# A change to a kernel

A Trainium2 kernel in raw Bass. Each change is traced through the code before it is run; then its result is given, and at the end why.

## The inputs

From the reference program:

~~~python
kernel_name = 'mk_gnn_resnorm_d1_gnn_r8_ba2033'
_drawn_inputs = setup_inputs
def setup_inputs(seed: int=0):
    np.random.seed(seed)
    _w = jnp.asarray
    def _rec_inputs():
        import jax
        import jax.numpy as jnp
        _gk = jax.random.key(seed)
        x = -0.000202 + 1 * jax.random.normal(jax.random.fold_in(_gk, 1), (6250, 128), jnp.float32)
        _s = jax.random.randint(jax.random.fold_in(_gk, 2), (100000,), 0, 6250, jnp.int32)
        _d = jax.random.randint(jax.random.fold_in(_gk, 3), (100000,), 0, 6250, jnp.int32)
        _loop = jnp.arange(6250, dtype=jnp.int32)
        src = jnp.concatenate([_s, _d, _loop])
        dst = jnp.concatenate([_d, _s, _loop])
        _o = jnp.argsort(dst, stable=True)
        src = src[_o]
        dst = dst[_o]
        edge_type_8 = jax.random.randint(jax.random.fold_in(_gk, 12), (206250,), 0, 8, jnp.int32)
        return (x, src, dst, edge_type_8)
    x, src, dst, edge_type_8 = _rec_inputs()
    def _L0_gnn_setup():
        import jax, jax.numpy as jnp
        import numpy as np
        N_NODES = 6250
        N_EDGES = 80000
        D_FEAT = 128
        NUM_RELS = 8
        EPS = 0.0
        key = jax.random.key(seed)
        k_feat, k_w, k_et, k_src, k_dst = jax.random.split(key, 5)
        feat = jax.random.normal(k_feat, (N_NODES, D_FEAT), dtype=jnp.float32)
        W = jax.random.normal(k_w, (NUM_RELS, D_FEAT, D_FEAT), dtype=jnp.float32) * 0.05
        etypes = jax.random.randint(k_et, (N_EDGES,), 0, NUM_RELS, dtype=jnp.int32)
        src = jax.random.randint(k_src, (N_EDGES,), 0, N_NODES, dtype=jnp.int32)
        dst = jax.random.randint(k_dst, (N_EDGES,), 0, N_NODES, dtype=jnp.int32)
        return {'feat': feat, 'W': W, 'etypes': etypes, 'src': src, 'dst': dst}
    _L0_gnn_all = _L0_gnn_setup()
    _L0_gnn_in = {k: v for k, v in _L0_gnn_all.items() if k in ('W',)}
    del _L0_gnn_all
    return {'x': x, 'src': src, 'dst': dst, 'edge_type_8': edge_type_8, 'L0_gnn_W': _L0_gnn_in['W']}
def setup_inputs(seed=0):
    import zlib
    import numpy as np
    out = dict(_drawn_inputs(seed))
    spreads = {}
    factors = {}
    for name, (base, spread) in spreads.items():
        noise = np.random.default_rng([zlib.crc32(name.encode()), seed]).standard_normal(out[name].shape)
        drawn = base * np.exp(spread * noise) if base else spread * noise
        out[name] = jnp.asarray(drawn.astype(out[name].dtype))
    for name, factor in factors.items():
        out[name] = (out[name] * factor).astype(out[name].dtype)
    return out
~~~

## The kernel

This version passes the check below. Parts that the changes do not touch are left out, as marked.

~~~python
import concourse.bass as bass
from concourse import mybir
from contextlib import ExitStack
FP32 = mybir.dt.float32
BF16 = mybir.dt.bfloat16
I32 = mybir.dt.int32
I16 = mybir.dt.int16
ALU = mybir.AluOpType
ACT = mybir.ActivationFunctionType
AX = mybir.AxisListType
EPS = 1e-5
P = 128
CH = 4
GE = CH * P
WIN = 24
SLOTS = 8
TURN = 16
QUART = 4
PARTS = 3
BANK = 512
PAD_DST = 32767
def build(nc, x, src, dst, etype, W, out):
    N, D = x.shape
    E = src.shape[0]
    R = W.shape[0]
    KEYS = WIN * R
    GROUPS = -(-E // GE)
    BLOCKS = -(-GROUPS // P)
    FULL = E // GE - (BLOCKS - 1) * P
    TAIL = E - (E // GE) * GE
    TURNS = GROUPS // (TURN + 1)
    DENSE = TURNS
    GATHERED = GROUPS - DENSE
    REST = GATHERED - TURNS * TURN
    ROUNDS = GATHERED // SLOTS
    assert REST == 3 * QUART and GATHERED - ROUNDS * SLOTS == QUART and TAIL > 0
    NODE_WINS = -(-N // BANK)
    ACC = NODE_WINS * BANK
    TILES = -(-N // P)
    LAST = N - (TILES - 1) * P
    PER = BANK // D
    BATCHES = -(-TILES // PER)
    SPLITS = 7
    ST = TILES // SPLITS
    assert ACC >= N + WIN and ST * SPLITS == TILES
    KEY_END = R * N
    assert (PAD_DST - N) * R > KEY_END and PAD_DST >= ACC
    CUTS = [0, 13, 25, 37, TILES]
    PIECES = len(CUTS) - 1
    WIDE = max(b - a for a, b in zip(CUTS, CUTS[1:]))
    SLOT_PIECES = [[n] for n in range(14)] + [[14, 15], []]
    ctx = ExitStack()
    with ctx:
        def sb(name, shape, dt=FP32):
            return ctx.enter_context(nc.sbuf_tensor(name, shape, dt))
        def ps(name):
            return ctx.enter_context(nc.psum_tensor(name, [P, BANK], FP32))
        def sem(name):
            return ctx.enter_context(nc.semaphore(name))
        acc = sb("acc", [D, ACC])
# ... lines 61 to 66 left out
        COLS = BLOCKS * P * CH
# ... lines 68 to 75 left out
        key_t = sb("key_t", [P, COLS])
        typ_t = sb("typ_t", [P, COLS], I16)
        dst_t = sb("dst_t", [P, COLS], I16)
        bases = sb("bases", [1, GROUPS], I32)
        W_sb = sb("W_sb", [D, R, D])
        x_parts = sb("x_parts", [P, TILES, PARTS, D], BF16)
        iota = sb("iota", [P, R * P])
# ... lines 83 to 87 left out
        ones = sb("ones", [P, 1])
        src_slot = sb("src_slot", [P, SLOTS + 1, CH], I32)
        rows = sb("rows", [P, SLOTS, CH, D])
        rows_d = sb("rows_d", [P, CH, D])
        src_b = sb("src_b", [P, 2, P], I32)
        node1h = sb("node1h", [P, 2, WIDE, P], BF16)
        onehot = sb("onehot", [P, QUART + 1, CH, KEYS])
        z_sb = sb("z_sb", [D, 2, R, QUART + 1, WIN])
        far_key = sb("far_key", [P, GE])
        lowest = sb("lowest", [P, BLOCKS])
        highest = sb("highest", [P, BLOCKS])
        low_high = sb("low_high", [P, 2])
        far = sb("far", [P, 1])
        flag = sb("flag", [1, 1], I32)
# ... lines 102 to 108 left out
        p_const = ps("p_const")
        key_iota = p_const[:, 0:KEYS]
        tile_nodes = p_const[:, BANK // 2:BANK // 2 + TILES]
        p_flag = p_const[0:1, BANK - 1:BANK]
        p_turn = [ps("p_turn0"), ps("p_turn1")]
        p_z = [ps("p_z0"), ps("p_z1")]
        p_zd = ps("p_zd")[:, 0:KEYS]
        p_h = [ps("p_h0"), ps("p_h1")]
        p_y = [p_turn[0], p_turn[1], p_z[0], p_z[1]]
        src_in = [sem(f"src_in{b}") for b in range(BLOCKS)]
        dst_typ_in = [sem(f"dst_typ_in{b}") for b in range(BLOCKS)]
        bases_in = sem("bases_in")
# ... lines 121 to 126 left out
        const_in_psum = sem("const_in_psum")
# ... lines 128 to 133 left out
        turned_out = sem("turned_out")
        far_parts = sem("far_parts")
        far_counted = sem("far_counted")
        far_summed = sem("far_summed")
        flag_ready = sem("flag_ready")
# ... lines 139 to 149 left out
        z_ready = sem("z_ready")
        z_copied = sem("z_copied")
        h_ready = sem("h_ready")
        added = sem("added")
# ... lines 154 to 175 left out
        stored = [sem(f"stored{i}") for i in range(4)]
        def is0(k):
            return isinstance(k, int) and k == 0
        def pos(k, s):
            return s if is0(k) else k * (TURN + 1) + (s - 1 + (s >= QUART))
        def pos_d(k):
            return k * (TURN + 1) + (QUART - 1)
        def through(k, q):
            return k * (TURN + 1) + QUART * (q + 1)
        def two_back(k, q):
            return (k, q - 2) if q >= 2 else (k - 1, q + 2)
        def n_stores(i, upto):
            n = 0
            for b in range(i, upto, 4):
                t0, t1 = b * PER, min(TILES, (b + 1) * PER)
                whole = min(t1, N // P)
                n += (whole > t0) + (whole < t1)
            return n
        block = ctx.enter_context(nc.Block())
        @block.sync
        def _(sp):
            def load(dram, into, b, done):
                n = P if b < BLOCKS - 1 else FULL
                e0 = b * P * GE
                sp.dma_start(into[0:n, b, :], dram[e0:e0 + n * GE].rearrange("(g e) -> g e", e=GE)).then_inc(done, 16)
                if b == BLOCKS - 1:
                    sp.dma_start(into[n:n + 1, b, 0:TAIL],
                                 dram[e0 + n * GE:E].rearrange("(g e) -> g e", g=1)).then_inc(done, 16)
            load(src, src_raw, 0, src_in[0])
            load(dst, dst_raw, 0, dst_typ_in[0])
            load(etype, typ_raw, 0, dst_typ_in[0])
            sp.wait_ge(pads_set, 3)
            for b in range(1, BLOCKS):
                load(src, src_raw, b, src_in[b])
                load(dst, dst_raw, b, dst_typ_in[b])
                load(etype, typ_raw, b, dst_typ_in[b])
            sp.dma_start(bases[0:1, 0:GROUPS - 1],
                         dst[0:(GROUPS - 1) * GE].rearrange("(o g e) -> o g e", o=1, e=GE)[:, :, 0],
                         allow_slow_non_contiguous=True).then_inc(bases_in, 16)
            sp.dma_start(bases[0:1, GROUPS - 1:GROUPS],
                         dst[(GROUPS - 1) * GE:(GROUPS - 1) * GE + 1].rearrange("(o g) -> o g", o=1)).then_inc(bases_in, 16)
            sp.dma_start(W_sb[:, :, :], W.rearrange("r i o -> i r o")).then_inc(w_in, 16)
            sp.wait_ge(x_pad, 1)
            sp.dma_start(x_f[:, 0:TILES - 1, :],
                         x[0:(TILES - 1) * P, :].rearrange("(t p) d -> p t d", p=P)).then_inc(x_in, 16)
            sp.dma_start(x_f[0:LAST, TILES - 1, :], x[(TILES - 1) * P:N, :]).then_inc(x_in, 16)
            def spread_src(k):
                for j in range(CH):
                    if not (isinstance(k, int) and j < 2):
                        sp.wait_ge(node1h_ready, (k - 1) * (CH * PIECES) + (j - 1) * PIECES)
                    sp.dma_start(src_b[:, j % 2, :],
                                 src[bass.ds(k * GE + j * P, P)].rearrange("(o e) -> o e", o=1).to_broadcast([P, P])
                                 ).then_inc(src_b_in[j % 2], 16)
# ... lines 229 to 243 left out
        def _(pool):
# ... lines 245 to 252 left out
            def gather(into, slot, done):
                for j in range(CH):
                    pool.indirect_dma_start(into[:, j, :], None, x[:, :],
                                            bass.IndirectOffsetOnAxis(ap=src_slot[:, slot, j:j + 1], axis=0)).then_inc(done, 16)
            pool.wait_ge(turned_out, 1)
            for s in range(SLOTS):
                pool.wait_ge(idx_ready[s], 1)
                gather(rows[:, s, :, :], s, landed[s])
            gather(rows_d, SLOTS, landed_d)
            with pool.Fori(2, ROUNDS + 1) as k:
                for s in range(SLOTS):
                    pool.wait_ge(turned_out, 1)
                    pool.wait_ge(idx_ready[s], k)
                    gather(rows[:, s, :, :], s, landed[s])
            for s in range(QUART):
                pool.wait_ge(idx_ready[s], ROUNDS + 1)
                gather(rows[:, s, :, :], s, landed[s])
            pool.wait_ge(flag_ready, 1)
            with pool.If(pool.value_load(flag[0:1, 0:1]) > 0):
                with pool.Fori(1, GROUPS + 1) as g1:
                    pool.wait_ge(turned_out, 1)
                    pool.wait_ge(st_idx, g1)
                    gather(rows[:, 0, :, :], 0, st_landed)
        @block.scalar
        def _(act):
            for b in range(BLOCKS):
                act.wait_ge(src_in[b], 16 if b < BLOCKS - 1 else 32)
                nc.scalar.copy(src_f[:, b, :], src_raw[:, b, :]).then_inc(src_cast, 1)
                for q, table in enumerate((src_t, key_t, typ_t, dst_t)):
                    n = 4 * b + q
                    act.wait_ge(turned, n + 1)
                    nc.scalar.copy(table[:, b * GE:(b + 1) * GE].rearrange("p (g j) -> p g j", j=CH),
                                   p_turn[n % 2][:, :].rearrange("p (j g) -> p g j", j=CH)).then_inc(turned_out, 1)
                    if n == 0:
                        act.wait_ge(turned_out, 1)
                        nc.scalar.copy(src_slot[:, SLOTS, :], src_t[:, 0:CH])
                        for s in range(SLOTS):
                            nc.scalar.copy(src_slot[:, s, :], src_t[:, (DENSE + s) * CH:(DENSE + s + 1) * CH]
                                           ).then_inc(idx_ready[s], 1)
                        act.wait_ge(iota_ready, 4)
                        nc.scalar.copy(key_iota, iota[:, 0:KEYS]).then_inc(const_in_psum, 1)
                        nc.scalar.copy(tile_nodes, nodes_of[:, :]).then_inc(const_in_psum, 1)
            def quarter(k, q, refill=True, n=QUART):
                for i in range(n):
                    s = q * QUART + i
                    act.wait_ge(z_ready, pos(k, s) + 1)
                    if i == 0 and not (is0(k) and q < 2):
                        act.wait_ge(h_ready, 4 * k + (q - 1))
                    nc.scalar.copy(z_sb[:, q % 2, :, i, :],
                                   p_z[s % 2][:, 0:KEYS].rearrange("p (d r) -> p r d", r=R)).then_inc(z_copied, 1)
                    if refill:
                        g = k * TURN + (DENSE + s + SLOTS)
                        nc.scalar.copy(src_slot[:, s % SLOTS, :], src_t[:, bass.ds(g * CH, CH)]
                                       ).then_inc(idx_ready[s % SLOTS], 1)
                    if is0(k):
                        split(s)
                if q == 0 and not is0(k):
                    act.wait_ge(z_ready, pos_d(k) + 1)
                    nc.scalar.copy(z_sb[:, 0, :, QUART, :],
                                   p_zd.rearrange("p (d r) -> p r d", r=R)).then_inc(z_copied, 1)
            def split(s):
                i = s - 4
                if 0 <= i < SPLITS:
                    act.wait_ge(x_in, 32)
                    nc.scalar.copy(x_parts[:, i * ST:(i + 1) * ST, 0, :], x_f[:, i * ST:(i + 1) * ST, :]).then_inc(x_hi, 1)
                i = s - 5
                if 0 <= i < SPLITS:
                    act.wait_ge(x_less_hi, i + 1)
                    nc.scalar.copy(x_parts[:, i * ST:(i + 1) * ST, 1, :], x_f[:, i * ST:(i + 1) * ST, :]).then_inc(x_mid, 1)
            for q in range(4):
                quarter(0, q)
            with act.Fori(1, TURNS) as k:
                for q in range(4):
                    quarter(k, q)
            quarter(TURNS, 0)
            quarter(TURNS, 1, refill=False)
            quarter(TURNS, 2, refill=False)
            act.wait_ge(far_summed, 1)
            nc.scalar.copy(flag[0:1, 0:1], p_flag).then_inc(flag_ready, 1)
            act.wait_ge(flag_ready, 1)
            with act.If(act.value_load(flag[0:1, 0:1]) > 0):
                def stray_group(g):
                    if not isinstance(g, int):
                        act.wait_ge(st_z_ready, g * CH)
                    nc.scalar.copy(src_slot[:, 0, :], src_t[:, bass.ds(g * CH, CH)]).then_inc(st_idx, 1)
                    for j in range(CH):
                        act.wait_ge(st_z_ready, g * CH + (j + 1))
                        for h in range(2):
                            last = nc.scalar.copy(st_z[:, 4 * h:4 * h + 4, :],
                                                  p_turn[h][:, :].rearrange("p (r e) -> p r e", e=P))
                        last.then_inc(st_z_copied, 1)
                        act.wait_ge(st_m_ready, g * CH + (j + 1))
                        nc.scalar.copy(st_msg[:, j, :], p_z[0][:, 0:D]).then_inc(st_m_copied, 1)
# ... lines 346 to 348 left out
            def deviations(b):
                t0, t1 = b * PER, min(TILES, (b + 1) * PER)
                n = min(P, N - t0 * P)
                act.wait_ge(aggregated, t1)
                nc.scalar.activation(std[0:n, t0:t1], mean_var[0:n, t0:t1, 1], ACT.Sqrt,
                                     bias=eps[0:n, 0:1], scale=1.0).then_inc(std_known, 1)
# ... lines 355 to 369 left out
        def _(dve):
# ... lines 371 to 388 left out
            def look_for_strays():
                for b in range(BLOCKS):
                    if b >= 1:
                        dve.wait_ge(far_parts, 3 * b)
                    nc.vector.scalar_tensor_tensor(far_key[:, :], key_f[:, b, :], float(KEY_END), key_f[:, b, :],
                                                   ALU.is_lt, ALU.mult).then_inc(far_parts, 1)
                    nc.vector.tensor_reduce(lowest[:, b:b + 1], key_f[:, b, :], AX.X, ALU.min).then_inc(far_parts, 1)
                    dve.wait_ge(far_parts, 3 * b + 2)
                    nc.vector.tensor_reduce(highest[:, b:b + 1], far_key[:, :], AX.X, ALU.max).then_inc(far_parts, 1)
                dve.wait_ge(far_parts, 3 * BLOCKS)
                nc.vector.tensor_reduce(low_high[:, 0:1], lowest[:, :], AX.X, ALU.min).then_inc(far_parts, 1)
                nc.vector.tensor_reduce(low_high[:, 1:2], highest[:, :], AX.X, ALU.max).then_inc(far_parts, 1)
                dve.wait_ge(far_parts, 3 * BLOCKS + 2)
                nc.vector.tensor_scalar(far[:, :], low_high[:, 0:1], 0.0, None, ALU.is_lt).then_inc(far_parts, 1)
                dve.wait_ge(far_parts, 3 * BLOCKS + 3)
                nc.vector.scalar_tensor_tensor(far[:, :], low_high[:, 1:2], float(KEYS), far[:, :],
                                               ALU.is_ge, ALU.add).then_inc(far_counted, 1)
            def build_onehot(g, i):
                kt = key_t[:, bass.ds(g * CH, CH)]
                nc.vector.tensor_tensor(onehot[:, i, :, :], key_iota.unsqueeze(1).to_broadcast([P, CH, KEYS]),
                                        kt.unsqueeze(2).to_broadcast([P, CH, KEYS]), ALU.is_equal).then_inc(onehot_ready, 1)
            def add_window(g, at, quarter_n, half, i, first=False):
                base = dve.value_load(bases[0:1, bass.ds(g, 1)], min_val=0, max_val=N - 1)
                if not first:
                    dve.wait_ge(added, at)
                dve.wait_ge(h_ready, quarter_n + 1)
                window = acc[:, bass.ds(base, WIN)]
                nc.vector.tensor_tensor(window, window, p_h[half][:, i * WIN:(i + 1) * WIN], ALU.add).then_inc(added, 1)
            def add_quarter(k, q):
                for i in range(QUART):
                    s = q * QUART + i
                    add_window(k * TURN + (DENSE + s), pos(k, s), 4 * k + q, q % 2, i, is0(k) and s == 0)
                if q == 0 and not is0(k):
                    add_window(k - 1, pos_d(k), 4 * k, 0, QUART)
            def compare_nodes(k, n):
                j, c = n // PIECES, n % PIECES
                t0, t1 = CUTS[c], CUTS[c + 1]
                if c == 0:
                    dve.wait_ge(src_b_in[j % 2], ((k - 1) * 2 + (j // 2 + 1)) * 16)
                dve.wait_ge(node1h_used, k * (CH * PIECES) + (n - 1))
                nc.vector.tensor_tensor(node1h[:, n % 2, 0:t1 - t0, :],
                                        src_b[:, j % 2, :].unsqueeze(1).to_broadcast([P, t1 - t0, P]),
                                        tile_nodes[:, t0:t1].unsqueeze(2).to_broadcast([P, t1 - t0, P]),
                                        ALU.is_equal).then_inc(node1h_ready, 1)
            def build_rows(k, j):
                dve.wait_ge(node1h_used, k * (CH * PIECES) + (j + 1) * PIECES)
                dve.wait_ge(z_ready, pos_d(k) + 1)
                nc.vector.tensor_reduce(rows_d[:, j, :], p_turn[j % 2][:, 0:PARTS * D].rearrange("p (a d) -> p d a", a=PARTS),
                                        AX.X, ALU.add).then_inc(rows_built, 1)
            def quarter(k, q, dense=True, n=QUART):
                for i in range(n):
                    s = q * QUART + i
                    if not (is0(k) and q == 0):
                        before = pos(k, s - QUART) if q else pos(k - 1, s + TURN - QUART)
                        dve.wait_ge(z_ready, before + 1)
                    build_onehot(k * TURN + (DENSE + s), i)
                    if is0(k):
                        split(s)
                    elif dense:
                        for piece in SLOT_PIECES[s]:
                            compare_nodes(k, piece)
                        if q >= 1 and i == 1:
                            build_rows(k, q - 1)
                if q == 0 and not is0(k):
                    dve.wait_ge(z_ready, pos_d(k - 1) + 1)
                    build_onehot(k - 1, QUART)
                if not (is0(k) and q < 2):
                    add_quarter(*two_back(k, q))
            def split(s):
                i = s - 8
                if 0 <= i < SPLITS:
                    dve.wait_ge(x_hi, i + 1)
                    piece = x_f[:, i * ST:(i + 1) * ST, :]
                    nc.vector.tensor_tensor(piece, piece, x_parts[:, i * ST:(i + 1) * ST, 0, :], ALU.subtract).then_inc(x_less_hi, 1)
                i = s - 9
                if 0 <= i < SPLITS:
                    dve.wait_ge(x_mid, i + 1)
                    nc.vector.tensor_tensor(x_parts[:, i * ST:(i + 1) * ST, 2, :], x_f[:, i * ST:(i + 1) * ST, :],
                                            x_parts[:, i * ST:(i + 1) * ST, 1, :], ALU.subtract).then_inc(x_split, 1)
            dve.wait_ge(turned_out, 2)
            dve.wait_ge(const_in_psum, 2)
            quarter(0, 0)
            look_for_strays()
            dve.wait_ge(turned_out, 4 * BLOCKS)
            dve.wait_ge(far_counted, 1)
            nc.vector.memset(x_f[:, TILES - 1, :], 0.0).then_inc(x_pad, 1)
            nc.vector.memset(acc[:, :], 0.0).then_inc(acc_zero, 1)
            dve.wait_ge(acc_zero, 3)
            dve.wait_ge(bases_in, 32)
            for q in range(1, 4):
                quarter(0, q)
            dve.wait_ge(added, through(0, 1))
            for b in range(BATCHES):
                n = min(PER, TILES - b * PER) * P
                if b < BATCHES - 1:
# ... lines 484 to 491 left out
                    last_add.then_inc(rows_built, CH)
            dve.wait_ge(res_added, BATCHES - 1)
            dve.wait_ge(rows_built, CH)
            with dve.Fori(1, TURNS) as k:
                for q in range(4):
                    quarter(k, q)
                build_rows(k, CH - 1)
            for q in range(3):
                quarter(TURNS, q, dense=False)
            add_quarter(TURNS, 1)
            add_quarter(TURNS, 2)
            dve.wait_ge(added, GROUPS)
            dve.wait_ge(flag_ready, 1)
            with dve.If(dve.value_load(flag[0:1, 0:1]) > 0):
                nc.vector.tensor_scalar(outside, key_t[:, :], 0.0, None, ALU.is_lt).then_inc(st_keyed, 1)
                nc.vector.tensor_scalar(stray, typ_t[:, :], float(P), pid1[:, 0:1], ALU.mult, ALU.add).then_inc(st_keyed, 1)
                dve.wait_ge(st_keyed, 2)
                nc.vector.scalar_tensor_tensor(outside, key_t[:, :], float(KEYS), outside,
                                               ALU.is_ge, ALU.add).then_inc(st_keyed, 1)
                dve.wait_ge(st_keyed, 3)
                nc.vector.tensor_tensor(stray, stray, outside, ALU.mult).then_inc(st_keyed, 1)
                dve.wait_ge(st_keyed, 4)
                nc.vector.tensor_scalar(stray, stray, -1.0, None, ALU.add).then_inc(st_keyed, 1)
                dve.wait_ge(st_keyed, 5)
                def stray_group(g):
                    first = isinstance(g, int)
                    for j in range(CH):
                        if not (first and j == 0):
                            dve.wait_ge(st_z_ready, g * CH + j)
                        nc.vector.tensor_tensor(st_key1h, iota[:, :],
                                                stray[:, bass.ds(g * CH + j, 1)].to_broadcast([P, R * P]),
                                                ALU.is_equal).then_inc(st_onehot, 1)
                    if not first:
                        dve.wait_ge(st_added, g * NODE_WINS)
                        dve.wait_ge(st_dstep, g * NODE_WINS)
                    nc.vector.tensor_copy(st_dst[:, :], dst_t[:, bass.ds(g * CH, CH)]).then_inc(st_keyed, 1)
                    with dve.Fori(0, NODE_WINS) as w:
                        n = g * NODE_WINS + w
                        dve.wait_ge(st_keyed, g + 6)
                        nc.vector.tensor_tensor(st_dst1h,
                                                iota[:, 0:BANK].unsqueeze(1).to_broadcast([P, CH, BANK]),
                                                st_dst[:, :].unsqueeze(2).to_broadcast([P, CH, BANK]),
                                                ALU.is_equal).then_inc(st_win, 1)
                        dve.wait_ge(st_win, n + 1)
                        nc.vector.tensor_scalar(st_dst[:, :], st_dst[:, :], float(-BANK), None,
                                                ALU.add).then_inc(st_dstep, 1)
                        dve.wait_ge(st_dstep, n + 1)
                        dve.wait_ge(st_sum, n + 1)
                        nodes = acc[:, bass.ds(w * BANK, BANK)]
                        nc.vector.tensor_tensor(nodes, nodes, p_z[1][:, :], ALU.add).then_inc(st_added, 1)
# ... lines 542 to 555 left out
            def finish(b):
                t0, t1 = b * PER, min(TILES, (b + 1) * PER)
                n = min(P, N - t0 * P)
                dve.wait_ge(std_known, b + 1)
                nc.vector.reciprocal(rstd[0:n, t0:t1], std[0:n, t0:t1]).then_inc(rstd_known, 1)
                dve.wait_ge(rstd_known, b + 1)
                nc.vector.scalar_tensor_tensor(shift[0:n, t0:t1], mean_var[0:n, t0:t1, 0], -1.0, rstd[0:n, t0:t1],
                                               ALU.mult, ALU.mult).then_inc(norm_known, 1)
# ... lines 564 to 569 left out
        def _(pe):
            pe.wait_ge(ident_ready, 2)
            for b in range(BLOCKS):
                for q, listed in enumerate((src_f, key_f, typ_f, dst_f)):
# ... lines 574 to 580 left out
                    for j in range(CH):
                        last = nc.tensor.transpose(p_turn[n % 2][:, j * P:(j + 1) * P], listed[:, b, j * P:(j + 1) * P],
                                                   ident[:, :])
                    last.then_inc(turned, 1)
            def sums(k, s):
                at = pos(k, s)
                pe.wait_ge(landed[s % SLOTS], (k * 2 + (s // SLOTS + 1)) * (16 * CH))
                pe.wait_ge(onehot_ready, at + 1)
                if not (is0(k) and s < 2):
                    pe.wait_ge(z_copied, (pos(k, s - 2) if s >= 2 else pos(k - 1, s + TURN - 2)) + 1)
                for j in range(CH):
                    last = nc.tensor.matmul(p_z[s % 2][:, 0:KEYS], rows[:, s % SLOTS, j, :], onehot[:, s % QUART, j, :],
                                            start=(j == 0), stop=(j == CH - 1))
                last.then_inc(z_ready, 1)
            def sums_dense(k):
                pe.wait_ge(landed_d, 16 * CH)
                pe.wait_ge(rows_built, k * CH)
                pe.wait_ge(onehot_ready, pos_d(k) + 1)
                pe.wait_ge(z_copied, pos_d(k - 1) + 1)
                for j in range(CH):
                    last = nc.tensor.matmul(p_zd, rows_d[:, j, :], onehot[:, QUART, j, :],
                                            start=(j == 0), stop=(j == CH - 1))
                last.then_inc(z_ready, 1)
            def products(k, q):
                n = QUART + (q == 0 and not is0(k))
                pe.wait_ge(z_copied, through(k, q))
                if not (is0(k) and q < 2):
                    pe.wait_ge(added, through(*two_back(k, q)))
                for r in range(R):
                    last = nc.tensor.matmul(p_h[q % 2][:, 0:n * WIN], W_sb[:, r, :],
                                            z_sb[:, q % 2, r, 0:n, :].rearrange("p i d -> p (i d)"),
                                            start=(r == 0), stop=(r == R - 1))
                last.then_inc(h_ready, 1)
            def dense_piece(k, n):
                j, c = n // PIECES, n % PIECES
                at = (k - 1) * (CH * PIECES) + n
                pe.wait_ge(node1h_ready, at + 1)
                if c == 0:
                    if j < 2:
                        pe.wait_ge(res_added, BATCHES - 1)
                    pe.wait_ge(rows_built, k * CH + (j - 1))
                for t in range(CUTS[c], CUTS[c + 1]):
                    last = nc.tensor.matmul(p_turn[j % 2][:, 0:PARTS * D], node1h[:, n % 2, t - CUTS[c], :],
                                            x_parts[:, t, :, :].rearrange("p a d -> p (a d)"),
                                            start=(t == 0), stop=(t == TILES - 1))
                last.then_inc(node1h_used, 1)
            def turn(k, quarters=4, dense=True):
                for q in range(quarters):
                    for s in range(q * QUART, (q + 1) * QUART):
                        sums(k, s)
                        if s == QUART - 1 and not is0(k):
                            sums_dense(k)
                        if dense and not is0(k):
                            for piece in SLOT_PIECES[s]:
                                dense_piece(k, piece)
                    if q >= 1:
                        products(k, q - 1)
                    elif not is0(k):
                        products(k - 1, 3)
            pe.wait_ge(w_in, 16)
            turn(0)
            pe.wait_ge(x_split, SPLITS)
            for b in range(BATCHES):
                if b >= 2:
                    pe.wait_ge(res_added, b - 1)
                for i in range(min(PER, TILES - b * PER)):
# ... lines 647 to 649 left out
                if b < BATCHES - 1:
                    last.then_inc(res_ready, 1)
                else:
                    last.then_inc(node1h_used, CH * PIECES)
            with pe.Fori(1, TURNS) as k:
                turn(k)
            turn(TURNS, quarters=3, dense=False)
            products(TURNS, 2)
            pe.wait_ge(far_counted, 1)
            pe.wait_ge(const_in_psum, 2)
            nc.tensor.matmul(p_flag, far[:, :], ones[:, :], start=True, stop=True).then_inc(far_summed, 1)
            pe.wait_ge(flag_ready, 1)
            with pe.If(pe.value_load(flag[0:1, 0:1]) > 0):
                def stray_group(g):
                    pe.wait_ge(st_landed, (g + 1) * (16 * CH))
                    for j in range(CH):
                        pe.wait_ge(st_onehot, g * CH + (j + 1))
                        for h in range(2):
                            last = nc.tensor.matmul(p_turn[h][:, :], rows[:, 0, j, :], st_key1h[:, h * BANK:(h + 1) * BANK],
                                                    start=True, stop=True)
                        last.then_inc(st_z_ready, 1)
                        pe.wait_ge(st_z_copied, g * CH + (j + 1))
                        if j >= 1:
                            pe.wait_ge(st_m_copied, g * CH + j)
                        for r in range(R):
                            last = nc.tensor.matmul(p_z[0][:, 0:D], st_z[:, r, :], W_sb[:, r, :],
                                                    start=(r == 0), stop=(r == R - 1))
                        last.then_inc(st_m_ready, 1)
                    with pe.Fori(0, NODE_WINS) as w:
                        pe.wait_ge(st_m_copied, (g + 1) * CH)
                        pe.wait_ge(st_win, g * NODE_WINS + w + 1)
                        for j in range(CH):
                            last = nc.tensor.matmul(p_z[1][:, :], st_msg[:, j, :], st_dst1h[:, j, :],
                                                    start=(j == 0), stop=(j == CH - 1))
                        last.then_inc(st_sum, 1)
# ... lines 685 to 697 left out
def kernel(x, src, dst, edge_type_8, L0_gnn_W):
# ... lines 699 to 703 left out
    for name, a in (("x", x), ("src", src), ("dst", dst), ("edge_type", edge_type_8), ("W", L0_gnn_W)):
        a = np.ascontiguousarray(a)
        arrays[f"in_{name}"] = a
        args.append(nc.dram_tensor(f"in_{name}", a.shape, mybir.dt.from_np(a.dtype), kind="ExternalInput").ap())
    args.append(nc.dram_tensor("out_0", arrays["in_x"].shape, FP32, kind="ExternalOutput").ap())
# ... lines 709 to 711 left out
~~~

## The check

Each version is built for the chip and then run in the instruction-level simulator with its race detector on. The run must end, and the outputs must be finite and agree with the reference within bounds. A version can fail by a data race, a semaphore race, a deadlock, NaN or inf, wrong values, a read of memory that it has not written, or a refusal by the build. The simulator fills memory that was never written with NaN and refuses most reads of bytes that still belong to an earlier tile.

## Change 1, to the kernel above

~~~diff
--- before.py
+++ after.py
@@ -13,9 +13,11 @@
 CH = 4
 GE = CH * P
 WIN = 24
-SLOTS = 8
-TURN = 16
-QUART = 4
+SLOTS = 7
+TURN = 14
+LOT = 7
+LOTS = TURN // LOT
+DAT = 3
 PARTS = 3
 BANK = 512
 PAD_DST = 32767
@@ -33,7 +35,11 @@
     GATHERED = GROUPS - DENSE
     REST = GATHERED - TURNS * TURN
     ROUNDS = GATHERED // SLOTS
-    assert REST == 3 * QUART and GATHERED - ROUNDS * SLOTS == QUART and TAIL > 0
+    REST_SLOTS = GATHERED - ROUNDS * SLOTS
+    REST_LOTS = [min(LOT, REST - n) for n in range(0, REST, LOT)]
+    BASE0 = -DENSE % 4
+    assert TURNS * TURN + SLOTS <= GATHERED
+    assert len(REST_LOTS) >= 2 and REST_SLOTS > 0 and TAIL > 0 and LOTS % 2 == 0
     NODE_WINS = -(-N // BANK)
     ACC = NODE_WINS * BANK
     TILES = -(-N // P)
@@ -48,7 +54,8 @@
     CUTS = [0, 13, 25, 37, TILES]
     PIECES = len(CUTS) - 1
     WIDE = max(b - a for a, b in zip(CUTS, CUTS[1:]))
-    SLOT_PIECES = [[n] for n in range(14)] + [[14, 15], []]
+    SLOT_PIECES = [[0], [1], [2], [3], [4, 5], [6], [7], [8], [9], [10, 11], [12], [13], [14, 15], []]
+    ROWS_AT = [4, 7, 10, TURN]
     ctx = ExitStack()
     with ctx:
         def sb(name, shape, dt=FP32):
@@ -76,7 +83,7 @@
         key_t = sb("key_t", [P, COLS])
         typ_t = sb("typ_t", [P, COLS], I16)
         dst_t = sb("dst_t", [P, COLS], I16)
-        bases = sb("bases", [1, GROUPS], I32)
+        bases = sb("bases", [1, BASE0 + GROUPS], I32)
         W_sb = sb("W_sb", [D, R, D])
         x_parts = sb("x_parts", [P, TILES, PARTS, D], BF16)
         iota = sb("iota", [P, R * P])
@@ -91,8 +98,8 @@
         rows_d = sb("rows_d", [P, CH, D])
         src_b = sb("src_b", [P, 2, P], I32)
         node1h = sb("node1h", [P, 2, WIDE, P], BF16)
-        onehot = sb("onehot", [P, QUART + 1, CH, KEYS])
-        z_sb = sb("z_sb", [D, 2, R, QUART + 1, WIN])
+        onehot = sb("onehot", [P, LOT + 1, CH, KEYS])
+        z_sb = sb("z_sb", [D, 2, R, LOT + 1, WIN])
         far_key = sb("far_key", [P, GE])
         lowest = sb("lowest", [P, BLOCKS])
         highest = sb("highest", [P, BLOCKS])
@@ -109,11 +116,11 @@
         p_const = ps("p_const")
         key_iota = p_const[:, 0:KEYS]
         tile_nodes = p_const[:, BANK // 2:BANK // 2 + TILES]
-        p_flag = p_const[0:1, BANK - 1:BANK]
         p_turn = [ps("p_turn0"), ps("p_turn1")]
         p_z = [ps("p_z0"), ps("p_z1")]
         p_zd = ps("p_zd")[:, 0:KEYS]
         p_h = [ps("p_h0"), ps("p_h1")]
+        p_flag = p_turn[0][0:1, BANK - 1:BANK]
         p_y = [p_turn[0], p_turn[1], p_z[0], p_z[1]]
         src_in = [sem(f"src_in{b}") for b in range(BLOCKS)]
         dst_typ_in = [sem(f"dst_typ_in{b}") for b in range(BLOCKS)]
@@ -177,13 +184,15 @@
         def is0(k):
             return isinstance(k, int) and k == 0
         def pos(k, s):
-            return s if is0(k) else k * (TURN + 1) + (s - 1 + (s >= QUART))
+            return s if is0(k) else k * (TURN + 1) + (s - 1 + (s >= DAT))
         def pos_d(k):
-            return k * (TURN + 1) + (QUART - 1)
-        def through(k, q):
-            return k * (TURN + 1) + QUART * (q + 1)
+            return k * (TURN + 1) + (DAT - 1)
+        def through(k, q, n=LOT):
+            return k * (TURN + 1) + (LOT * q + n)
         def two_back(k, q):
-            return (k, q - 2) if q >= 2 else (k - 1, q + 2)
+            return (k, q - 2) if q >= 2 else (k - 1, q + LOTS - 2)
+        def in_first_lots(k, q):
+            return is0(k) and q < 2
         def n_stores(i, upto):
             n = 0
             for b in range(i, upto, 4):
@@ -209,10 +218,10 @@
                 load(src, src_raw, b, src_in[b])
                 load(dst, dst_raw, b, dst_typ_in[b])
                 load(etype, typ_raw, b, dst_typ_in[b])
-            sp.dma_start(bases[0:1, 0:GROUPS - 1],
+            sp.dma_start(bases[0:1, BASE0:BASE0 + GROUPS - 1],
                          dst[0:(GROUPS - 1) * GE].rearrange("(o g e) -> o g e", o=1, e=GE)[:, :, 0],
                          allow_slow_non_contiguous=True).then_inc(bases_in, 16)
-            sp.dma_start(bases[0:1, GROUPS - 1:GROUPS],
+            sp.dma_start(bases[0:1, BASE0 + GROUPS - 1:BASE0 + GROUPS],
                          dst[(GROUPS - 1) * GE:(GROUPS - 1) * GE + 1].rearrange("(o g) -> o g", o=1)).then_inc(bases_in, 16)
             sp.dma_start(W_sb[:, :, :], W.rearrange("r i o -> i r o")).then_inc(w_in, 16)
             sp.wait_ge(x_pad, 1)
@@ -264,7 +273,7 @@
                     pool.wait_ge(turned_out, 1)
                     pool.wait_ge(idx_ready[s], k)
                     gather(rows[:, s, :, :], s, landed[s])
-            for s in range(QUART):
+            for s in range(REST_SLOTS):
                 pool.wait_ge(idx_ready[s], ROUNDS + 1)
                 gather(rows[:, s, :, :], s, landed[s])
             pool.wait_ge(flag_ready, 1)
@@ -292,43 +301,42 @@
                         act.wait_ge(iota_ready, 4)
                         nc.scalar.copy(key_iota, iota[:, 0:KEYS]).then_inc(const_in_psum, 1)
                         nc.scalar.copy(tile_nodes, nodes_of[:, :]).then_inc(const_in_psum, 1)
-            def quarter(k, q, refill=True, n=QUART):
+            def copy_lot(k, q, n=LOT, refill=LOT):
                 for i in range(n):
-                    s = q * QUART + i
+                    s = q * LOT + i
                     act.wait_ge(z_ready, pos(k, s) + 1)
-                    if i == 0 and not (is0(k) and q < 2):
-                        act.wait_ge(h_ready, 4 * k + (q - 1))
+                    if i == 0 and not in_first_lots(k, q):
+                        act.wait_ge(h_ready, LOTS * k + (q - 1))
                     nc.scalar.copy(z_sb[:, q % 2, :, i, :],
                                    p_z[s % 2][:, 0:KEYS].rearrange("p (d r) -> p r d", r=R)).then_inc(z_copied, 1)
-                    if refill:
+                    if i < refill:
                         g = k * TURN + (DENSE + s + SLOTS)
                         nc.scalar.copy(src_slot[:, s % SLOTS, :], src_t[:, bass.ds(g * CH, CH)]
                                        ).then_inc(idx_ready[s % SLOTS], 1)
                     if is0(k):
                         split(s)
-                if q == 0 and not is0(k):
-                    act.wait_ge(z_ready, pos_d(k) + 1)
-                    nc.scalar.copy(z_sb[:, 0, :, QUART, :],
-                                   p_zd.rearrange("p (d r) -> p r d", r=R)).then_inc(z_copied, 1)
+                    elif s == DAT - 1:
+                        act.wait_ge(z_ready, pos_d(k) + 1)
+                        nc.scalar.copy(z_sb[:, 0, :, LOT, :],
+                                       p_zd.rearrange("p (d r) -> p r d", r=R)).then_inc(z_copied, 1)
             def split(s):
-                i = s - 4
+                i = s - 5
                 if 0 <= i < SPLITS:
                     act.wait_ge(x_in, 32)
                     nc.scalar.copy(x_parts[:, i * ST:(i + 1) * ST, 0, :], x_f[:, i * ST:(i + 1) * ST, :]).then_inc(x_hi, 1)
-                i = s - 5
+                i = s - 7
                 if 0 <= i < SPLITS:
                     act.wait_ge(x_less_hi, i + 1)
                     nc.scalar.copy(x_parts[:, i * ST:(i + 1) * ST, 1, :], x_f[:, i * ST:(i + 1) * ST, :]).then_inc(x_mid, 1)
-            for q in range(4):
-                quarter(0, q)
-            with act.Fori(1, TURNS) as k:
-                for q in range(4):
-                    quarter(k, q)
-            quarter(TURNS, 0)
-            quarter(TURNS, 1, refill=False)
-            quarter(TURNS, 2, refill=False)
+            for q in range(LOTS):
+                copy_lot(0, q)
             act.wait_ge(far_summed, 1)
             nc.scalar.copy(flag[0:1, 0:1], p_flag).then_inc(flag_ready, 1)
+            with act.Fori(1, TURNS) as k:
+                for q in range(LOTS):
+                    copy_lot(k, q)
+            for q, n in enumerate(REST_LOTS):
+                copy_lot(TURNS, q, n, refill=max(0, min(LOT, GATHERED - SLOTS - TURNS * TURN - q * LOT)))
             act.wait_ge(flag_ready, 1)
             with act.If(act.value_load(flag[0:1, 0:1]) > 0):
                 def stray_group(g):
@@ -407,19 +415,25 @@
                 kt = key_t[:, bass.ds(g * CH, CH)]
                 nc.vector.tensor_tensor(onehot[:, i, :, :], key_iota.unsqueeze(1).to_broadcast([P, CH, KEYS]),
                                         kt.unsqueeze(2).to_broadcast([P, CH, KEYS]), ALU.is_equal).then_inc(onehot_ready, 1)
-            def add_window(g, at, quarter_n, half, i, first=False):
-                base = dve.value_load(bases[0:1, bass.ds(g, 1)], min_val=0, max_val=N - 1)
-                if not first:
-                    dve.wait_ge(added, at)
-                dve.wait_ge(h_ready, quarter_n + 1)
-                window = acc[:, bass.ds(base, WIN)]
-                nc.vector.tensor_tensor(window, window, p_h[half][:, i * WIN:(i + 1) * WIN], ALU.add).then_inc(added, 1)
-            def add_quarter(k, q):
-                for i in range(QUART):
-                    s = q * QUART + i
-                    add_window(k * TURN + (DENSE + s), pos(k, s), 4 * k + q, q % 2, i, is0(k) and s == 0)
+            def load_bases(g, n):
+                return nc.values_load_multi_w_load_instructions(
+                    bases[0:1, bass.ds(g + BASE0, n)], engines=[dve.engine], min_val=0, max_val=N - 1)[1]
+            def bases_of_lot(k, q, n=LOT):
+                of = list(load_bases(k * TURN + (DENSE + q * LOT), n))
                 if q == 0 and not is0(k):
-                    add_window(k - 1, pos_d(k), 4 * k, 0, QUART)
+                    of.insert(DAT, load_bases(k - 1, 1)[0])
+                return of
+            def add_lot(k, q, of):
+                for i, base in enumerate(of):
+                    at = (0 if is0(k) else k * (TURN + 1) - 1 + (q > 0)) + q * LOT + i
+                    mid = q == 0 and not is0(k)
+                    column = (LOT if i == DAT else i - (i > DAT)) if mid else i
+                    if not (is0(k) and at == 0):
+                        dve.wait_ge(added, at)
+                    dve.wait_ge(h_ready, LOTS * k + (q + 1))
+                    window = acc[:, bass.ds(base, WIN)]
+                    nc.vector.tensor_tensor(window, window, p_h[q % 2][:, column * WIN:(column + 1) * WIN],
+                                            ALU.add).then_inc(added, 1)
             def compare_nodes(k, n):
                 j, c = n // PIECES, n % PIECES
                 t0, t1 = CUTS[c], CUTS[c + 1]
@@ -435,39 +449,38 @@
                 dve.wait_ge(z_ready, pos_d(k) + 1)
                 nc.vector.tensor_reduce(rows_d[:, j, :], p_turn[j % 2][:, 0:PARTS * D].rearrange("p (a d) -> p d a", a=PARTS),
                                         AX.X, ALU.add).then_inc(rows_built, 1)
-            def quarter(k, q, dense=True, n=QUART):
+            def compare_lot(k, q, dense=True, n=LOT):
                 for i in range(n):
-                    s = q * QUART + i
+                    s = q * LOT + i
+                    if dense and not is0(k) and s in ROWS_AT:
+                        build_rows(k, ROWS_AT.index(s))
                     if not (is0(k) and q == 0):
-                        before = pos(k, s - QUART) if q else pos(k - 1, s + TURN - QUART)
+                        before = pos(k, s - LOT) if q else pos(k - 1, s + TURN - LOT)
                         dve.wait_ge(z_ready, before + 1)
                     build_onehot(k * TURN + (DENSE + s), i)
                     if is0(k):
                         split(s)
-                    elif dense:
+                        continue
+                    if s == DAT - 1:
+                        dve.wait_ge(z_ready, pos_d(k - 1) + 1)
+                        build_onehot(k - 1, LOT)
+                    if dense:
                         for piece in SLOT_PIECES[s]:
                             compare_nodes(k, piece)
-                        if q >= 1 and i == 1:
-                            build_rows(k, q - 1)
-                if q == 0 and not is0(k):
-                    dve.wait_ge(z_ready, pos_d(k - 1) + 1)
-                    build_onehot(k - 1, QUART)
-                if not (is0(k) and q < 2):
-                    add_quarter(*two_back(k, q))
             def split(s):
-                i = s - 8
+                i = s - 7
                 if 0 <= i < SPLITS:
                     dve.wait_ge(x_hi, i + 1)
                     piece = x_f[:, i * ST:(i + 1) * ST, :]
                     nc.vector.tensor_tensor(piece, piece, x_parts[:, i * ST:(i + 1) * ST, 0, :], ALU.subtract).then_inc(x_less_hi, 1)
-                i = s - 9
+                i = s - 8
                 if 0 <= i < SPLITS:
                     dve.wait_ge(x_mid, i + 1)
                     nc.vector.tensor_tensor(x_parts[:, i * ST:(i + 1) * ST, 2, :], x_f[:, i * ST:(i + 1) * ST, :],
                                             x_parts[:, i * ST:(i + 1) * ST, 1, :], ALU.subtract).then_inc(x_split, 1)
             dve.wait_ge(turned_out, 2)
             dve.wait_ge(const_in_psum, 2)
-            quarter(0, 0)
+            compare_lot(0, 0)
             look_for_strays()
             dve.wait_ge(turned_out, 4 * BLOCKS)
             dve.wait_ge(far_counted, 1)
@@ -475,9 +488,13 @@
             nc.vector.memset(acc[:, :], 0.0).then_inc(acc_zero, 1)
             dve.wait_ge(acc_zero, 3)
             dve.wait_ge(bases_in, 32)
-            for q in range(1, 4):
-                quarter(0, q)
-            dve.wait_ge(added, through(0, 1))
+            for q in range(1, LOTS):
+                compare_lot(0, q)
+                if q >= 2:
+                    add_lot(0, q - 2, bases_of_lot(0, q - 2))
+            split(TURN)
+            if LOTS > 2:
+                dve.wait_ge(added, through(0, LOTS - 3))
             for b in range(BATCHES):
                 n = min(PER, TILES - b * PER) * P
                 if b < BATCHES - 1:
@@ -492,17 +509,28 @@
                     last_add.then_inc(rows_built, CH)
             dve.wait_ge(res_added, BATCHES - 1)
             dve.wait_ge(rows_built, CH)
-            with dve.Fori(1, TURNS) as k:
-                for q in range(4):
-                    quarter(k, q)
-                build_rows(k, CH - 1)
-            for q in range(3):
-                quarter(TURNS, q, dense=False)
-            add_quarter(TURNS, 1)
-            add_quarter(TURNS, 2)
+            def turn(k):
+                for q in range(LOTS):
+                    compare_lot(k, q)
+                    if q == LOTS - 1:
+                        build_rows(k, CH - 1)
+                    back = two_back(k, q)
+                    add_lot(*back, bases_of_lot(*back))
+            turn(1)
+            with dve.Fori(2, TURNS) as k:
+                turn(k)
+            for q, n in enumerate(REST_LOTS):
+                compare_lot(TURNS, q, dense=False, n=n)
+                back = two_back(TURNS, q)
+                add_lot(*back, bases_of_lot(*back))
+            ends = [(TURNS, q) for q in range(len(REST_LOTS))][-2:]
+            of_ends = [bases_of_lot(*e, REST_LOTS[e[1]]) for e in ends]
+            dve.wait_ge(flag_ready, 1)
+            strays = dve.value_load(flag[0:1, 0:1])
+            for e, of in zip(ends, of_ends):
+                add_lot(*e, of)
             dve.wait_ge(added, GROUPS)
-            dve.wait_ge(flag_ready, 1)
-            with dve.If(dve.value_load(flag[0:1, 0:1]) > 0):
+            with dve.If(strays > 0):
                 nc.vector.tensor_scalar(outside, key_t[:, :], 0.0, None, ALU.is_lt).then_inc(st_keyed, 1)
                 nc.vector.tensor_scalar(stray, typ_t[:, :], float(P), pid1[:, 0:1], ALU.mult, ALU.add).then_inc(st_keyed, 1)
                 dve.wait_ge(st_keyed, 2)
@@ -589,7 +617,7 @@
                 if not (is0(k) and s < 2):
                     pe.wait_ge(z_copied, (pos(k, s - 2) if s >= 2 else pos(k - 1, s + TURN - 2)) + 1)
                 for j in range(CH):
-                    last = nc.tensor.matmul(p_z[s % 2][:, 0:KEYS], rows[:, s % SLOTS, j, :], onehot[:, s % QUART, j, :],
+                    last = nc.tensor.matmul(p_z[s % 2][:, 0:KEYS], rows[:, s % SLOTS, j, :], onehot[:, s % LOT, j, :],
                                             start=(j == 0), stop=(j == CH - 1))
                 last.then_inc(z_ready, 1)
             def sums_dense(k):
@@ -598,17 +626,18 @@
                 pe.wait_ge(onehot_ready, pos_d(k) + 1)
                 pe.wait_ge(z_copied, pos_d(k - 1) + 1)
                 for j in range(CH):
-                    last = nc.tensor.matmul(p_zd, rows_d[:, j, :], onehot[:, QUART, j, :],
+                    last = nc.tensor.matmul(p_zd, rows_d[:, j, :], onehot[:, LOT, j, :],
                                             start=(j == 0), stop=(j == CH - 1))
                 last.then_inc(z_ready, 1)
-            def products(k, q):
-                n = QUART + (q == 0 and not is0(k))
-                pe.wait_ge(z_copied, through(k, q))
-                if not (is0(k) and q < 2):
+            def products(k, q, n=LOT):
+                with_dense = q == 0 and not is0(k)
+                pe.wait_ge(z_copied, through(k, q, n))
+                if not in_first_lots(k, q):
                     pe.wait_ge(added, through(*two_back(k, q)))
+                m = LOT + 1 if with_dense else n
                 for r in range(R):
-                    last = nc.tensor.matmul(p_h[q % 2][:, 0:n * WIN], W_sb[:, r, :],
-                                            z_sb[:, q % 2, r, 0:n, :].rearrange("p i d -> p (i d)"),
+                    last = nc.tensor.matmul(p_h[q % 2][:, 0:m * WIN], W_sb[:, r, :],
+                                            z_sb[:, q % 2, r, 0:m, :].rearrange("p i d -> p (i d)"),
                                             start=(r == 0), stop=(r == R - 1))
                 last.then_inc(h_ready, 1)
             def dense_piece(k, n):
@@ -624,22 +653,26 @@
                                             x_parts[:, t, :, :].rearrange("p a d -> p (a d)"),
                                             start=(t == 0), stop=(t == TILES - 1))
                 last.then_inc(node1h_used, 1)
-            def turn(k, quarters=4, dense=True):
-                for q in range(quarters):
-                    for s in range(q * QUART, (q + 1) * QUART):
+            def turn(k, sizes=(LOT,) * LOTS, dense=True):
+                for q, n in enumerate(sizes):
+                    for s in range(q * LOT, q * LOT + n):
+                        if s == q * LOT + 1 and not (is0(k) and q == 0):
+                            products(*((k, q - 1) if q else (k - 1, LOTS - 1)))
                         sums(k, s)
-                        if s == QUART - 1 and not is0(k):
+                        if is0(k):
+                            continue
+                        if s == DAT - 1:
                             sums_dense(k)
-                        if dense and not is0(k):
+                        if dense:
                             for piece in SLOT_PIECES[s]:
                                 dense_piece(k, piece)
-                    if q >= 1:
-                        products(k, q - 1)
-                    elif not is0(k):
-                        products(k - 1, 3)
             pe.wait_ge(w_in, 16)
             turn(0)
+            pe.wait_ge(far_counted, 1)
+            pe.wait_ge(turned_out, 4 * BLOCKS)
+            nc.tensor.matmul(p_flag, far[:, :], ones[:, :], start=True, stop=True).then_inc(far_summed, 1)
             pe.wait_ge(x_split, SPLITS)
+            pe.wait_ge(flag_ready, 1)
             for b in range(BATCHES):
                 if b >= 2:
                     pe.wait_ge(res_added, b - 1)
@@ -651,15 +684,13 @@
                     last.then_inc(res_ready, 1)
                 else:
                     last.then_inc(node1h_used, CH * PIECES)
-            with pe.Fori(1, TURNS) as k:
+            turn(1)
+            with pe.Fori(2, TURNS) as k:
                 turn(k)
-            turn(TURNS, quarters=3, dense=False)
-            products(TURNS, 2)
-            pe.wait_ge(far_counted, 1)
-            pe.wait_ge(const_in_psum, 2)
-            nc.tensor.matmul(p_flag, far[:, :], ones[:, :], start=True, stop=True).then_inc(far_summed, 1)
-            pe.wait_ge(flag_ready, 1)
-            with pe.If(pe.value_load(flag[0:1, 0:1]) > 0):
+            strays = pe.value_load(flag[0:1, 0:1])
+            turn(TURNS, sizes=REST_LOTS, dense=False)
+            products(TURNS, len(REST_LOTS) - 1, REST_LOTS[-1])
+            with pe.If(strays > 0):
                 def stray_group(g):
                     pe.wait_ge(st_landed, (g + 1) * (16 * CH))
                     for j in range(CH):
~~~

### Trace

1. Hunks in order:
 - Constants: SLOTS 7, TURN 14, LOT 7, LOTS 2, DAT 3. Derived counts, asserts and BASE0 follow.
 - SLOT_PIECES and ROWS_AT spread the 16 dense pieces and 4 row builds over 14 slots.
 - `bases` is shifted by BASE0; `onehot` and `z_sb` get LOT + 1 columns.
 - `p_flag` moves from the p_const bank to p_turn[0].
 - `pos`, `pos_d`, `through`, `two_back` are re-indexed.
 - Pool: REST_SLOTS final gathers.
 - Scalar: `copy_lot`, new split offsets, flag copy moved before the loop.
 - Vector: `load_bases`, `add_lot`, `compare_lot`, `split(TURN)`, static turn 1, strays loaded early.
 - Tensor: products at the second slot of a lot, flag matmul after turn 0, strays loaded early.

2. Counts. E = 206250, GROUPS = 403, BLOCKS = 4. TURNS = 403 // 15 = 26, DENSE = 26, GATHERED = 377, REST = 377 − 364 = 13, ROUNDS = 53, REST_SLOTS = 6, REST_LOTS = [7, 6], BASE0 = 2. Asserts: 364 + 7 = 371 ≤ 377, two lots, LOTS even. SLOT_PIECES has 14 entries covering 0..15. All hold.

3. Space. onehot grows by 3·3072 = 9216 B, z_sb by 4608 B, bases by 8; rows shrinks by 2048, src_slot by 16. Net is +11768 B per partition. The total depends on left-out allocations and views, so it cannot be formed. Product outputs are at most 8·24 = 192 fp32 columns, inside a bank.

4. Position counts. Turn 0 gives 0..13. For k = 1: s = 0,1,2 → 14,15,16; pos_d = 17; s = 3 → 18; s = 13 → 28; k = 2 starts at 29. Vector builds the dense one-hot after s = 2, Tensor calls `sums_dense` after `sums(k, 2)`, and Scalar copies it at `s == DAT - 1`. All three share the order. through(k,0) = 15k+7, through(k,1) = 15k+14, matching 7 + dense and then 7. The last turn ends at through(26,1,6) = 390 + 13 = 403.

5. Gathers. Slot s needs landed (2k + s//7 + 1)·64. In turn 26, s = 0..6 use round 53 and s = 7..12 round 54. Pool supplies 53 rounds and six more. idx_ready is 1 + 52 through turn 25, plus refill = 377−7−364 = 6 in lot 0 of turn 26 (groups 397..402), then 0. Each refill follows z_ready for that slot, so the old rows and indices have been consumed.

6. Could one-hots be overwritten early? Slot i is reused after `before = pos(k, s - LOT)` or pos(k−1, s+7), and Tensor reads `onehot[:, s % LOT`. The dense column waits pos_d(k−1)+1; for k = 1 that is 3, harmless because column LOT was unused. These close.

7. Startup split. Scalar does hi pieces at s = 5..11 and mid at 7..13; Vector subtracts at 7..13 and finishes at 8..14, the last from `split(TURN)`. Scalar at s = 5 waits x_in, after x_pad. Vector sets x_pad after `compare_lot(0, 0)`, whose split does nothing for s ≤ 6; no circular wait. At s = 8 Vector wants x_mid 1, from Scalar s = 7, which wants x_less_hi 1 from Vector s = 7. The last x_mid 7 comes at Scalar s = 13. x_split reaches 7.

8. The moved flag. Does p_flag collide with p_turn[0]? Tensor waits `pe.wait_ge(turned_out, 4 * BLOCKS)`, so all 16 transposed tables have been read. Scalar reads column 511 after far_summed; Tensor waits flag_ready before the residual writes. The Trainium skill says any two engines in one bank and quadrant collide; these waits separate them. The removed const_in_psum wait might have covered the writing of `ones`, but turned_out 16 follows Scalar's `iota_ready` wait on the strict FIFO, so ordering at least as strong remains. far is covered by far_counted.
 
9. The residual reuses p_turn. x_split 7 and flag_ready both come from work after Scalar copied slot 13. Later `sums(1, 0)` needs onehot_ready 15, which Vector sends only after res_added 12 and rows_built 4, hence after its residual reads. The old wait on added before the residual vanishes; with LOTS = 2 no window has been added yet, so nothing needs it.

10. Products and adds. products(0,0) runs in turn 0 before s = 8 at z_copied 7; products(0,1) in turn 1 before s = 1 at 14. products(1,0) waits added 7: Vector adds lot (0,0) after `compare_lot(1, 0)`, without needing Tensor's s = 8. products(1,1) in turn 2 waits added 14, reached at the end of Vector turn 1. In middle turn 10, products(10,0) waits added 142 = through(9,0), reached halfway through Vector turn 10. Scalar lot (k,0) waits h_ready 2k−1 and (k,1) 2k, the earlier use of each z_sb half. No cycle appears.

11. `add_lot` counts: k = 1, q = 0 gives at 14..21, q = 1 gives 22..28. Base index 3 is the inserted dense group and maps to column 7; indices 4..7 map to 3..6. Turn 1 is static, so the first add sees k = 0 and skips its wait. At the end (26,0) gives 8 adds and (26,1) gives 6, total 403. Every accumulation waits the preceding `added`, which matters because the skill says Vector's DRAIN does not protect a same-engine read after write.

12. Base loads. Indices start at 28 + 14k + 7q, dense at k+1; the last is 404 of 405. Both DMAs write the shifted range and bases_in 32 precedes any load. Starts such as 35 are not multiples of 4, so BASE0 does not align every lot. The Trainium skill does not say that a register load needs more than element alignment; 4-byte elements satisfy that. Fourteen bases plus strays stay live at the end; no printed line shows a register limit.

13. Dense pieces. PE finishes piece 3 at s = 3, 7 at s = 6, 11 at s = 9, 15 at s = 12; Vector builds rows at 4, 7, 10 and the end. Piece 8 at s = 7 needs rows_built 4k+1, sent at Vector s = 4; piece 12 at s = 10 needs 4k+2, sent at s = 7. Is a node1h half freed? Piece 5 waits used 16k+4, meaning piece 3 has finished. rows_d is overwritten only after z_ready pos_d(k)+1. rows_built ends at 4 + 4·25 = 104, exactly what `sums_dense(26)` wants.

14. The flag values. Tensor waited flag_ready before the residual; Vector waits it before its value load; Scalar and Pool still wait. The branches are later but read an unchanged word. take_stats and normalise are partly left out and are not judged.

15. No failing line was found. The riskiest access is the flag matmul in p_turn[0], closed by turned_out 16 before and flag_ready after; next is the batched base load, whose count and range agree. The remaining uncertainty is allocation size and the builder's register handling. The forecast is that the version passes.

Verdict before the run: it passes the check (chance of passing: 80 in 100).

### Result

The version passed the check.

## Why change 1 passed

A near version deadlocked:

~~~text
DeadlockException: Deadlock detected!
simulate(): machine quiescent with 45 timeline(s) still parked — deadlock:
  core 0 I-1050: parked on SemWait { wait: SyncWait { sync_type: semaphore, id: 129, ant_name: Some("x_hi"), wait_mode: sem_ge_imm, wait_value: Some(1), wait_reg: None }, receive_overhead_ns: 7 }
  core 0 I-2979: parked on SemWait { wait: SyncWait { sync_type: semaphore, id: 152, ant_name: Some("z_copied"), wait_mode: sem_ge_imm, wait_value: Some(5), wait_reg: None }, receive_overhead_ns: 29 }
[cut]
~~~

From that version to this one:

~~~diff
--- before.py
+++ after.py
@@ -321,9 +321,9 @@
                                        p_zd.rearrange("p (d r) -> p r d", r=R)).then_inc(z_copied, 1)
             def split(s):
-                i = s - 3
+                i = s - 5
                 if 0 <= i < SPLITS:
                     act.wait_ge(x_in, 32)
                     nc.scalar.copy(x_parts[:, i * ST:(i + 1) * ST, 0, :], x_f[:, i * ST:(i + 1) * ST, :]).then_inc(x_hi, 1)
-                i = s - 4
+                i = s - 7
                 if 0 <= i < SPLITS:
                     act.wait_ge(x_less_hi, i + 1)
@@ -469,10 +469,10 @@
                             compare_nodes(k, piece)
             def split(s):
-                i = s - 6
+                i = s - 7
                 if 0 <= i < SPLITS:
                     dve.wait_ge(x_hi, i + 1)
                     piece = x_f[:, i * ST:(i + 1) * ST, :]
                     nc.vector.tensor_tensor(piece, piece, x_parts[:, i * ST:(i + 1) * ST, 0, :], ALU.subtract).then_inc(x_less_hi, 1)
-                i = s - 7
+                i = s - 8
                 if 0 <= i < SPLITS:
                     dve.wait_ge(x_mid, i + 1)
@@ -493,4 +493,5 @@
                 if q >= 2:
                     add_lot(0, q - 2, bases_of_lot(0, q - 2))
+            split(TURN)
             if LOTS > 2:
                 dve.wait_ge(added, through(0, LOTS - 3))
@@ -672,4 +673,5 @@
             nc.tensor.matmul(p_flag, far[:, :], ones[:, :], start=True, stop=True).then_inc(far_summed, 1)
             pe.wait_ge(x_split, SPLITS)
+            pe.wait_ge(flag_ready, 1)
             for b in range(BATCHES):
                 if b >= 2:
@@ -683,7 +685,7 @@
                 else:
                     last.then_inc(node1h_used, CH * PIECES)
-            with pe.Fori(1, TURNS) as k:
+            turn(1)
+            with pe.Fori(2, TURNS) as k:
                 turn(k)
-            pe.wait_ge(flag_ready, 1)
             strays = pe.value_load(flag[0:1, 0:1])
             turn(TURNS, sizes=REST_LOTS, dense=False)
~~~

The place most easily broken is the ring between Vector's first lot and the load of `x`. Scalar's first split waits `act.wait_ge(x_in, 32)`. Sync issues that load only after `sp.wait_ge(x_pad, 1)`, and Vector raises `x_pad` after `compare_lot(0, 0)` and `look_for_strays()`. Any wait on `x_hi` inside slots 0 to 6 therefore waits for something Vector itself has yet to release.

The near version had `i = s - 6` in Vector's split, so slot 6 waited for `x_hi` 1: the park of I-1050, likely that subtraction. Scalar, with `i = s - 3`, had made its fourth `z_copied` increment at slot 3 and then stopped on `x_in`. Tensor's `sums(0, 6)` needs 5, which is likely I-2979.

Vector's `i = s - 7` moves the first wait to slot 7, after the memset that raises `x_pad`. Its second stage, `i = s - 8`, then needs slot 14, and `split(TURN)` supplies it; without that line `x_split` would end at 6 while Tensor waits for 7 (not run). Scalar's later offsets do not break this ring by themselves.

The rule comes from the code: an in-order engine must not wait for work that depends on its own later instruction.

On a chip. No chip run of this version is shown, and a pass in the simulator leaves that open.

The trace in hindsight. The forecast was right. Step 7 decided it: "whose split does nothing for s ≤ 6; no circular wait" is the exact condition the near version broke, and its 8..14 range with `split(TURN)` accounts for `x_split` 7. Step 9 leans on residual matmul lines that are partly left out, and step 8 on an `iota_ready` set that is not printed. The result settles, for the simulator and the build, step 3's open space total and step 12's doubts about the batched loads and the live registers.

To carry over. When the turn or lot length of a pipeline changes, recheck every slot offset against the point where the same engine releases the data that the offset's wait depends on, and check that the last shifted slot is still issued.
